# A change to a kernel

A Trainium2 kernel in raw Bass. Each change is traced through the code before it is run; then its result is given, and at the end why.

## The inputs

From the reference program:

~~~python
kernel_name = 'mk_macaron_d2_jaxref_r8_f5cf4f'
~~~

The reference program's inputs, by name, type and shape:

~~~text
L0_attn_x: float32 [16, 256, 128]
L0_attn_Wqa: float32 [128, 64]
L0_attn_Wqb: float32 [64, 128]
L0_attn_Wkva: float32 [128, 32]
L0_attn_Wkvb: float32 [32, 64]
L0_attn_Wout: float32 [128, 128]
L0_attn_bout: float32 [128]
L0_ffn_w_gate: float32 [352, 128]
L0_ffn_w_up: float32 [352, 128]
L0_ffn_w_down: float32 [128, 352]
L1_attn_Wqkv: float32 [128, 384]
L1_attn_bqkv: float32 [384]
L1_attn_Wout: float32 [128, 128]
L1_attn_bout: float32 [128]
L1_ffn_router_w: float32 [8, 128]
L1_ffn_w_gate: float32 [8, 128, 512]
L1_ffn_w_up: float32 [8, 128, 512]
L1_ffn_w_down: float32 [8, 512, 128]
~~~

## The kernel

This version passes the check below. Parts that the changes do not touch are left out, as marked.

~~~python
from contextlib import ExitStack
import numpy as np
import concourse.bass as bass
from concourse import mybir
F32 = mybir.dt.float32
BF16 = mybir.dt.bfloat16
I32 = mybir.dt.int32
ALU = mybir.AluOpType
ACT = mybir.ActivationFunctionType
AX = mybir.AxisListType
P = 128
D = 128
B, S = 16, 256
NT = B * S // P
EPS = 1e-5
I0 = 352
BLK = 16
NBX, NBH = D // BLK, I0 // BLK
HC = [(0, 128), (128, 128), (256, 96)]
EXPO, HALF = 0x7F800000, 0x00400000
MAGIC = 1.5 * 2.0 ** 22
NUDGE = 1.0 - 2.0 ** -22
H, DH = 16, 8
SL = 64
QL, KVL = 64, 32
NEG = -1e30
NE, FF = 8, 512
FC = FF // P
GT = 4
NG = NT // GT
DR = D + 1
RING = 4
NS = 72
TABLES = P + 2 * P + 3 * 384
assert NS % RING == 0 and NS >= (2 * NT * P + NE * (P - 1)) // P
CR = 2
ROUND = 1.5 * 2.0 ** 23
def ds(start, n):
    return slice(start, start + n) if isinstance(start, int) else bass.ds(start, n)
class Chain:
    def __init__(self, eng, sem):
        self.eng, self.sem, self.base, self.n = eng, sem, 0, 0
    def did(self, ins):
        ins.then_inc(self.sem, 1)
        self.n += 1
    def settle(self):
        self.wait_ge(self.sem, self.base + self.n)
    def wait_ge(self, sem, value):
        self.eng.wait_ge(sem, value)
    def run(self, ins):
        self.did(ins)
        self.settle()
    def enter(self, i, per_pass):
        self.start = self.base + self.n
        self.base, self.n, self.per_pass = self.start + i * per_pass, 0, per_pass
    def leave(self, passes):
        assert self.n == self.per_pass, (self.n, self.per_pass)
        self.base, self.n = self.start + passes * self.per_pass, 0
def quantise(nc, ch, src, t, cols, free=None, read=None):
# ... lines 60 to 64 left out
    v = nc.vector
    ch.run(v.tensor_reduce(amax, blocks, AX.X, ALU.max, apply_absolute_value=True))
    if free:
        ch.wait_ge(*free)
    ch.run(v.tensor_scalar(scale, amax, 1.0 / 6.0, 1e-12, ALU.mult, ALU.max))
    ch.run(v.reciprocal(inv, scale))
    ch.run(v.tensor_scalar(inv, inv, NUDGE * 2.0 ** 22, None, ALU.mult))
# ... lines 72 to 78 left out
    ch.run(v.tensor_scalar(mg.bitcast(I32), xn.bitcast(I32), 0x7FFFFFFF, None, ALU.bitwise_and))
    ch.run(v.tensor_scalar(mg, mg, MAGIC, None, ALU.max))
    return v.scalar_tensor_tensor(xn, xn, 2.0 ** -22, mg, ALU.mult, ALU.add)
def split_bias(v, ch, k):
    ch.did(v.memset(k.bias[:, :], 0.0))
    ch.run(v.tensor_copy(k.bpart[:, :], k.bload[:, :]))
    ch.did(v.tensor_copy(k.bias[0:1, :], k.bpart[0:1, :]))
    ch.run(v.tensor_tensor(k.bload[:, :], k.bload[:, :], k.bpart[:, :], ALU.subtract))
    ch.run(v.tensor_copy(k.bpart[:, :], k.bload[:, :]))
    ch.did(v.tensor_copy(k.bias[32:33, :], k.bpart[32:33, :]))
    ch.run(v.tensor_tensor(k.bload[:, :], k.bload[:, :], k.bpart[:, :], ALU.subtract))
    return v.tensor_copy(k.bias[64:65, :], k.bload[64:65, :])
QD = 6
def dequantise(nc, out, t, cols, minus, done):
    c = slice(*cols)
    b = slice(cols[0] // BLK, cols[1] // BLK)
    nb = (cols[1] - cols[0]) // BLK
    q = t["mg"][:, c]
    nc.gpsimd.tensor_tensor(q, t["xn"][:, c], t["mg"][:, c], ALU.subtract).then_inc(minus[0], 1)
    nc.gpsimd.wait_ge(*minus)
    nc.gpsimd.tensor_tensor(out[:, c].rearrange("p (n k) -> p n k", k=BLK), q.rearrange("p (n k) -> p n k", k=BLK),
                            t["scale"][:, b].unsqueeze(2).broadcast_to([P, nb, BLK]), ALU.mult).then_inc(done, 1)
class Stats:
    def __init__(self, k):
        self.k = k
        self.var = k.sem("variances_ready")
        self.std = k.sem("square_roots_ready")
        self.ready = k.sem("statistics_ready")
    def vector(self, eng, ch, phase):
        k, v = self.k, self.k.nc.vector
        me, ve, mo, vo = (k.bn[:, :, c] for c in (1, 2, 4, 5))
        ch.did(v.tensor_tensor(k.mean[:, :], me, mo, ALU.add))
        ch.did(v.tensor_tensor(k.nt[:, :], me, mo, ALU.subtract))
        ch.run(v.tensor_tensor(k.veps[:, :], ve, vo, ALU.add))
        ch.did(v.tensor_scalar(k.mean[:, :], k.mean[:, :], 0.5, None, ALU.mult))
        ch.did(v.tensor_scalar(k.veps[:, :], k.veps[:, :], 1.0 / D, EPS, ALU.mult, ALU.add))
        ch.run(v.tensor_tensor(k.nt[:, :], k.nt[:, :], k.nt[:, :], ALU.mult))
        v.scalar_tensor_tensor(k.veps[:, :], k.nt[:, :], 0.25, k.veps[:, :], ALU.mult, ALU.add).then_inc(self.var, 1)
        eng.wait_ge(self.std, phase + 1)
        ch.run(v.reciprocal(k.rstd[:, :], k.std[:, :]))
        ch.run(v.tensor_tensor(k.nt[:, :], k.rstd[:, :], k.rstd[:, :], ALU.mult))
        ch.run(v.tensor_tensor(k.nt[:, :], k.nt[:, :], k.veps[:, :], ALU.mult))
        ch.run(v.tensor_scalar(k.nt[:, :], k.nt[:, :], -0.5, 1.5, ALU.mult, ALU.add))
        ch.run(v.tensor_tensor(k.rstd[:, :], k.rstd[:, :], k.nt[:, :], ALU.mult))
        v.scalar_tensor_tensor(k.nmr[:, :], k.mean[:, :], -1.0, k.rstd[:, :], ALU.mult, ALU.mult).then_inc(self.ready, 1)
    def scalar(self, eng, phase):
        k = self.k
        eng.wait_ge(self.var, phase + 1)
        k.nc.scalar.activation(k.std[:, :], k.veps[:, :], ACT.Sqrt).then_inc(self.std, 1)
def bn_stats(k, tile):
    return k.nc.vector.bn_stats(k.bn[:, ds(tile, 1), :], k.X[:, ds(tile, 1), :])
def normalise(k, tile, out):
    return k.nc.vector.tensor_scalar(out, k.X[:, ds(tile, 1), :], k.mean[:, ds(tile, 1)],
                                     k.rstd[:, ds(tile, 1)], ALU.subtract, ALU.mult)
class Ffn:
    N = NT // 2
    XC, HC_, ALL = (0, 2 * D), (2 * D, 2 * D + 2 * I0), (0, 2 * D + 2 * I0)
# ... lines 136 to 153 left out
    def rounds(self, eng, fn, ch=None, per=0):
# ... lines 155 to 167 left out
    def cols(self, x, h):
        return self.ALL if x and h else self.XC if x else self.HC_
    def vector(self, eng, ch):
        k, v = self.k, self.k.nc.vector
        x0, q0 = self.x0, self.q0
        def fn(z, x, h, back):
            if h:
                eng.wait_ge(self.s_silu, x0 + z - 1)
# ... lines 176 to 181 left out
            quantise(k.nc, ch, k.xh, k.qt, self.cols(x, h), free,
                     (self.s_xn_read, x0 + z + 1) if x else None).then_inc(self.s_rounded, 1)
            if back:
                self.add(eng, z - 3)
        self.rounds(eng, fn, ch, QD)
        self.add(eng, self.N - 1)
    def add(self, eng, i):
        k, v = self.k, self.k.nc.vector
        eng.wait_ge(self.s_y_ps, self.x0 + i + 1)
        v.scalar_tensor_tensor(k.X[:, ds(2 * i, 2), :], k.PS[:, 7, 0:256].rearrange("p (a b) -> p a b", a=2),
                               0.5, k.X[:, ds(2 * i, 2), :], ALU.mult, ALU.add).then_inc(self.s_added, 1)
        eng.wait_ge(self.s_added, self.x0 + i + 1)
        for j in range(2):
            bn_stats(k, 2 * i + j)
    def gpsimd(self, eng, ch):
        k = self.k
        x0, q0 = self.x0, self.q0
        def fn(z, x, h, back):
            eng.wait_ge(self.s_rounded, q0 + z + 1)
            if x and (not isinstance(z, int) or z or self.run):
                eng.wait_ge(self.s_xqT_ps, x0 + z)
            if back or (h and self.run):
                eng.wait_ge(self.s_hqT_ps, x0 + z - 2)
            dequantise(k.nc, k.xhq, k.qt, self.cols(x, h), (self.s_minus, q0 + z + 1), self.s_scaled)
        self.rounds(eng, fn)
    def tensor(self, eng):
        k, t = self.k, self.k.nc.tensor
        x0, q0 = self.x0, self.q0
        def fn(z, x, h, back):
            eng.wait_ge(self.s_scaled, q0 + z + 1)
            if x:
                for j in range(2):
                    last = t.transpose(k.PS[:, 4, j * P:(j + 1) * P], k.xhq[:, j * D:(j + 1) * D], k.ident[:, :])
                last.then_inc(self.s_xqT_ps, 1)
            if h:
                for j in range(2):
                    for c, (o, w) in enumerate(HC):
                        o += 2 * D + j * I0
                        last = t.transpose(k.PS[0:w, 5 + j, c * P:(c + 1) * P], k.xhq[:, o:o + w], k.ident[:, :])
                last.then_inc(self.s_hqT_ps, 1)
            if x:
                eng.wait_ge(self.s_xqT, x0 + z + 1)
                if not isinstance(z, int) or z or self.run:
                    eng.wait_ge(self.s_h, x0 + z)
                for j in range(2):
                    for w, bank in ((0, 0), (1, 2)):
                        last = t.matmul(k.PS[:, bank + j, 0:I0], k.xqT[:, j * P:(j + 1) * P], k.wguT[:, w, :],
                                        start=True, stop=True)
                last.then_inc(self.s_gu_ps, 1)
            if h:
                eng.wait_ge(self.s_hqT, x0 + z - 1)
                if back:
                    eng.wait_ge(self.s_added, x0 + z - 2)
                for j in range(2):
                    for c, (o, w) in enumerate(HC):
                        last = t.matmul(k.PS[:, 7, j * D:(j + 1) * D], k.hqT[0:w, j, c, :], k.wdT[0:w, c, :],
                                        start=c == 0, stop=c == 2)
                last.then_inc(self.s_y_ps, 1)
        self.rounds(eng, fn)
    def scalar(self, eng):
        k, s = self.k, self.k.nc.scalar
        x0, n = self.x0, self.N
        def normalised(i):
            for j in range(2):
                ins = s.activation(k.xh[:, j * D:(j + 1) * D], k.X[:, ds(2 * i + j, 1), :].squeeze(1), ACT.Identity,
                                   bias=k.nmr[:, ds(2 * i + j, 1)], scale=k.rstd[:, ds(2 * i + j, 1)])
            ins.then_inc(self.s_xn, 1)
        eng.wait_ge(self.k.sem("statistics_ready"), self.phase + 1)
        normalised(0)
        def fn(z, x, h, back):
            if x:
                if not (isinstance(z, int) and z == n - 1):
                    eng.wait_ge(self.s_xn_read, x0 + z + 1)
                    normalised(z + 1)
                eng.wait_ge(self.s_xqT_ps, x0 + z + 1)
                if not isinstance(z, int) or z or self.run:
                    eng.wait_ge(self.s_gu_ps, x0 + z)
                s.activation(k.xqT[:, :], k.PS[:, 4, 0:256], ACT.Copy).then_inc(self.s_xqT, 1)
            if h:
                eng.wait_ge(self.s_hqT_ps, x0 + z - 1)
                if back:
                    eng.wait_ge(self.s_y_ps, x0 + z - 2)
                s.activation(k.hqT[:, :, 0:2, :].rearrange("p a b c -> p a (b c)"), k.PS[:, 5:7, 0:256], ACT.Copy)
                s.activation(k.hqT[0:96, :, 2, :], k.PS[0:96, 5:7, 256:384], ACT.Copy).then_inc(self.s_hqT, 1)
            if x:
                eng.wait_ge(self.s_gu_ps, x0 + z + 1)
                if not isinstance(z, int) or z or self.run:
                    eng.wait_ge(self.s_h, x0 + z)
                s.activation(k.sg[:, :, :], k.PS[:, 0:2, 0:I0], ACT.Silu).then_inc(self.s_silu, 1)
        self.rounds(eng, fn)
class Attention:
    def __init__(self, k, run, low_rank):
        self.k, self.low, self.run = k, low_rank, run
        self.b0 = run * B
        name = "attn"
        self.KH = 8 if low_rank else H
        self.KP = self.KH * SL // P
        self.GV = 4 if low_rank else H
        self.W = D + (self.KH + self.GV) * DH
        self.NK0 = P if low_rank else S
        self.scale = DH ** -0.5 if low_rank else float(np.float32(1.0 / np.sqrt(D)))
        self.s_xn = k.sem(name + "_xn")
        self.s_xnT_ps = k.sem(name + "_xnT_ps")
        self.s_xnT = k.sem(name + "_xnT")
        self.s_low_ps = k.sem(name + "_low_ps")
        self.s_low = k.sem(name + "_low")
        self.s_proj_ps = k.sem(name + "_proj_ps")
        self.s_r = k.sem(name + "_r")
        self.s_v = k.sem(name + "_v")
        self.s_rope = k.sem(name + "_rope")
        self.s_split_q = k.sem(name + "_split_q")
        self.s_split_k = k.sem(name + "_split_k")
        self.s_kT = k.sem(f"attn_kT{run}")
        self.s_qT = k.sem(f"attn_qT{run}")
        self.s_go = k.sem("attn_go")
        self.s_nat_ps = k.sem(name + "_nat_ps")
        self.s_nat_read = k.sem(name + "_nat_read")
        self.s_m = k.sem(name + "_m")
        self.s_mT_ps = k.sem(name + "_mT_ps")
        self.s_mrow = k.sem(name + "_mrow")
        self.s_mput = k.sem(f"attn_mput{run}")
        self.s_s_ps = k.sem(name + "_s_ps")
        self.s_p = k.sem(name + "_p")
        self.s_pv = k.sem(name + "_pv")
        self.s_heads = k.sem(name + "_heads")
        self.s_back_ps = k.sem(name + "_back_ps")
        self.s_o = k.sem(name + "_o")
        self.s_oT_ps = k.sem(name + "_oT_ps")
        self.s_oT = k.sem(name + "_oT")
        self.s_y_ps = k.sem(name + "_y_ps")
        self.s_added = k.sem(name + "_added")
        self.s_zero = k.sem(name + "_zero")
        self.s_pool = k.sem(name + "_pool")
        self.before, self.bank, self.cleared = None, 2, None
    ORDER = [(0, "x"), (3, "s", 5), (0, "xT"), (1, "nat", 0), (3, "s", 6), (2, "mT"), (3, "pv", 2), (0, "low"),
             (1, "nat", 1), (3, "s", 7), (0, "proj"), (1, "nat", 2), (3, "pv", 3), (3, "evac", 1), (2, "s", 0),
             (1, "nat", 3), (0, "rope"), (2, "s", 1), (3, "back"), (1, "nat", 4), (3, "norm"), (0, "split", 0),
             (2, "s", 2), (2, "pv", 0), (1, "nat", 5), (0, "split", 1), (2, "s", 3), (0, "stk", 0), (1, "nat", 6),
             (3, "oT"), (2, "s", 4), (2, "pv", 1), (2, "evac", 0), (0, "stk", 1), (1, "nat", 7), (3, "y"),
             (1, "max"), (3, "add")]
    BUFFERED = ("xT", "proj", "s", "nat", "back")
    SMALL = ("low", "mT", "oT", "y")
    STEPS, FIRST, PASSES = B + 3, 6, 3
    def read(self, name, a, b):
        return {"s": (self.s_p, 8 * b + a + 1), "nat": (self.s_nat_read, 8 * b + a + 1),
                "back": (self.s_o, b + 1), "xT": (self.s_xnT, b + 1),
                "proj": (self.s_r, b + 1), "low": (self.s_low, b + 1), "mT": (self.s_mrow, b + 1),
                "oT": (self.s_oT, b + 1), "y": (self.s_added, b + 1)}[name]
    def users(self, t, names):
        for stage, name, *arg in self.ORDER:
            if name in names and (name != "low" or self.low):
                if not isinstance(t, int) or 0 <= t - stage - self.b0 < B:
                    yield name, arg[0] if arg else 0, t - stage
    def walk(self, eng, fn, ch=None, per=0):
        turn = 0
        def step(t, phase):
            nonlocal turn
            pairs, small = ([u for d in (2, 1) for u in self.users(t - d, names)] for names in (self.BUFFERED, self.SMALL))
            for stage, name, *arg in self.ORDER:
                b, a = t - stage, arg[0] if arg else 0
                if isinstance(t, int) and not 0 <= b - self.b0 < B:
                    continue
                self.before = self.cleared = None
                if name in self.BUFFERED:
                    self.bank = 2 + 2 * (turn % 3)
                    if len(pairs) >= 3:
                        self.before = self.read(*pairs[-3])
                    if name == "back":
                        self.back = self.bank
                    pairs.append((name, a, b))
                    turn += 1
                elif name in self.SMALL and (name != "low" or self.low):
                    if small:
                        self.cleared = self.read(*small[-1])
                    small.append((name, a, b))
                fn(name, a, b, (phase - stage) % 3)
        for t in range(self.FIRST):
            step(self.b0 + t, t)
        with eng.Fori(0, self.PASSES) as j:
            if ch:
                ch.enter(j, 3 * per)
            for i in range(3):
                step(3 * j + (self.b0 + self.FIRST + i), self.FIRST + i)
            if ch:
                ch.leave(self.PASSES)
        for t in range(self.FIRST + 3 * self.PASSES, self.STEPS):
            step(self.b0 + t, t)
    @staticmethod
    def later(b, n=1):
        return not isinstance(b, int) or b >= n
    def nat_cols(self):
        return [(S, P), (0, S)] if self.low else [(0, S), (S, S)]
    def s_cols(self):
        return [(P, 0, S), (0, P, P)] if self.low else [(0, 0, S), (S, 0, S)]
    def masks(self, transposed):
        k, two = self.k, lambda x: x.rearrange("p (b c) -> p b c", b=2)
        if not self.low:
            return [(lambda b: b[:, P:P + 192], k.band[:, 0:192]), (lambda b: b[:, 192:384], k.band[:, 192:384])]
        if transposed:
            return [(lambda b: two(b[:, 0:2 * P])[:, :, 0:64], two(k.causal_s[:, 0:P])),
                    (lambda b: b[:, 0:2 * P], k.causal_s[:, P:3 * P])]
        return [(lambda b: b[:, P:3 * P], k.causal_n[:, 0:2 * P]),
                (lambda b: two(b[:, P:3 * P])[:, :, 64:P], two(k.causal_n[:, 2 * P:3 * P]))]
    def masked(self, t, transposed):
        k = self.k
        for e, (cols, table) in enumerate(self.masks(transposed)):
            for u in range(2):
                rows = slice(SL * u, SL * u + SL)
                last = t.matmul(cols(k.PS[:, self.bank + u, :]), k.eye2[rows, e, :], table[rows], start=False,
                                stop=e == 1, skip_group_check=True)
        return last
    def tensor(self, eng):
        k, t = self.k, self.k.nc.tensor
        KP = self.KP
        eng.wait_ge(self.s_zero, 4 * self.run + 4)
        eng.wait_ge(self.s_pool, self.run + 1)
        def fn(name, a, b, p):
            if self.before:
                eng.wait_ge(*self.before)
            if self.cleared:
                eng.wait_ge(*self.cleared)
            if name == "xT":
                eng.wait_ge(self.s_xn, b + 1)
                for j in range(2):
                    last = t.transpose(k.PS[:, self.bank, j * P:(j + 1) * P], k.xn[:, j, :], k.ident[:, :])
                last.then_inc(self.s_xnT_ps, 1)
            elif name == "low" and self.low:
                eng.wait_ge(self.s_xnT, b + 1)
                t.matmul(k.PS[0:QL + KVL, 1, 0:S], k.wa[:, :], k.xnT[:, :], start=True,
                         stop=True).then_inc(self.s_low_ps, 1)
            elif name == "proj":
                if self.low:
                    eng.wait_ge(self.s_low, b + 1)
                else:
                    eng.wait_ge(self.s_xnT, b + 1)
                for j in range(2):
                    tok = slice(j * P, (j + 1) * P)
                    if self.low:
                        t.matmul(k.PS[:, self.bank + j, 0:D], k.low[0:QL, tok], k.wb[0:QL, 0:D], start=True, stop=True)
                        last = t.matmul(k.PS[:, self.bank + j, D:D + 96], k.low[QL:QL + KVL, tok],
                                        k.wb[QL:QL + KVL, D:D + 96], start=True, stop=True)
                    else:
                        t.matmul(k.PS[:, self.bank + j, 0:3 * D], k.xnT[:, tok], k.wqkv[:, :], start=True, stop=False)
                        last = t.matmul(k.PS[:, self.bank + j, 0:3 * D], k.onesb[:, :], k.bias[:, 0:3 * D],
                                        start=False, stop=True)
                last.then_inc(self.s_proj_ps, 1)
            elif name == "nat":
                if a == 0:
                    eng.wait_ge(self.s_kT, 32 * (b - self.b0 + 1))
                    eng.wait_ge(self.s_qT, 32 * (b - self.b0 + 1))
                for j, (c, n) in enumerate(self.nat_cols()):
                    for u in range(2):
                        rows = slice(SL * u, SL * u + SL)
                        kg = (2 * a + u) // 4 if self.low else a
                        t.matmul(k.PS[:, self.bank + u, c:c + n], k.qT[p][rows, a, j * P:(j + 1) * P],
                                 k.kT[p][rows, kg, 0:n], start=j == 0, stop=False, skip_group_check=True)
                self.masked(t, False).then_inc(self.s_nat_ps, 1)
            elif name == "mT":
                eng.wait_ge(self.s_m, b + 1)
                bank = k.PS[0:32, 1, :].bitcast(BF16)
                for j in range(2):
                    last = t.transpose(bank[:, j * P:(j + 1) * P], k.mh[:, j, :], k.identb[:, :])
                last.then_inc(self.s_mT_ps, 1)
            elif name == "s":
# ... lines 446 to 453 left out
                self.masked(t, True).then_inc(self.s_s_ps, 1)
            elif name == "pv":
                eng.wait_ge(self.s_p, 8 * b + 2 * a + 2)
                if a == 0:
                    eng.wait_ge(self.s_v, b + 1)
                    if self.later(b):
                        eng.wait_ge(self.s_heads, 2 * b)
                if a == 2:
# ... lines 462 to 469 left out
                last.then_inc(self.s_pv, 1)
            elif name == "back":
                eng.wait_ge(self.s_heads, 2 * b + 2)
                for j in range(2):
                    for g in range(4):
                        last = t.transpose(k.PS[:, self.bank + j, g * P:(g + 1) * P], k.heads[:, g, j * P:(j + 1) * P],
                                           k.ident[:, :])
                last.then_inc(self.s_back_ps, 1)
            elif name == "oT":
                eng.wait_ge(self.s_o, b + 1)
                for j in range(2):
                    last = t.transpose(k.PS[:, 1, j * P:(j + 1) * P], k.o[:, j, :], k.ident[:, :])
                last.then_inc(self.s_oT_ps, 1)
            elif name == "y":
                eng.wait_ge(self.s_oT, b + 1)
                wo, bo = (k.wout0, k.bias[:, 3 * D:4 * D]) if self.low else (k.wout1, k.bias[:, 4 * D:5 * D])
                for j in range(2):
                    y = k.PS[:, 1, j * D:(j + 1) * D]
                    t.matmul(y, k.oT[:, j * P:(j + 1) * P], wo[:, :], start=True, stop=False)
                    last = t.matmul(y, k.onesb[:, :], bo, start=False, stop=True)
                last.then_inc(self.s_y_ps, 1)
        self.walk(eng, fn)
    def scalar(self, eng):
        k, s = self.k, self.k.nc.scalar
        def fn(name, a, b, p):
            if name == "xT":
                eng.wait_ge(self.s_xnT_ps, b + 1)
                if self.later(b):
                    eng.wait_ge(self.s_low_ps if self.low else self.s_proj_ps, b)
                s.activation(k.xnT[:, :], k.PS[:, self.bank, 0:S], ACT.Copy).then_inc(self.s_xnT, 1)
            elif name == "low" and self.low:
                eng.wait_ge(self.s_low_ps, b + 1)
                if self.later(b):
                    eng.wait_ge(self.s_proj_ps, b)
                s.activation(k.low[:, :], k.PS[0:QL + KVL, 1, 0:S], ACT.Copy).then_inc(self.s_low, 1)
            elif name == "proj":
                eng.wait_ge(self.s_proj_ps, b + 1)
                if self.later(b):
                    eng.wait_ge(self.s_split_q, b)
                    eng.wait_ge(self.s_split_k, b)
                    eng.wait_ge(self.s_v, b)
                s.activation(k.r0[:, :, 0:self.W], k.PS[:, self.bank:self.bank + 2, 0:self.W],
                             ACT.Copy).then_inc(self.s_r, 1)
            elif name == "mT":
                eng.wait_ge(self.s_mT_ps, b + 1)
                if self.later(b, self.b0 + 1):
                    eng.wait_ge(self.s_mput, 64 * (b - self.b0))
                s.activation(k.mrow[:, :], k.PS[0:32, 1, 0:P].bitcast(BF16), ACT.Copy).then_inc(self.s_mrow, 1)
            elif name == "s":
                eng.wait_ge(self.s_s_ps, 8 * b + a + 1)
                if a % 2 == 0 and (a >= 4 or self.later(b)):
                    eng.wait_ge(self.s_pv, 4 * b + a // 2 - 1)
                w = S + self.NK0
                s.activation(k.pt[:, a % 4, :, 0:w], k.PS[:, self.bank:self.bank + 2, 0:w], ACT.Exp,
                             scale=self.scale).then_inc(self.s_p, 1)
            elif name == "evac":
                eng.wait_ge(self.s_pv, 4 * b + 2 * a + 2)
                if a == 0 and self.later(b):
                    eng.wait_ge(self.s_back_ps, b)
                s.activation(k.heads[:, 2 * a:2 * a + 2, :], k.PS[:, 0, :].rearrange("p (g t) -> p g t", g=2),
                             ACT.Copy).then_inc(self.s_heads, 1)
            elif name == "oT":
                eng.wait_ge(self.s_oT_ps, b + 1)
                if self.later(b):
                    eng.wait_ge(self.s_y_ps, b)
                s.activation(k.oT[:, :], k.PS[:, 1, 0:S], ACT.Copy).then_inc(self.s_oT, 1)
        self.walk(eng, fn)
    def vector(self, eng, ch):
        k, v = self.k, self.k.nc.vector
        low, n = self.low, H + self.KH
        v.memset(k.qs[:, :, :].bitcast(F32), 0.0).then_inc(self.s_zero, 1)
        v.memset(k.vt[:, :, :, :], 0.0).then_inc(self.s_zero, 1)
        v.memset(k.v[2], 0.0).then_inc(self.s_zero, 1)
        eng.wait_ge(self.s_zero, 4 * self.run + 3)
        ch.did(v.memset(k.vt[:, :, :, DH:DH + 1], 1.0))
        v.memset(k.v[2][:, :, :, DH:DH + 1], 1.0).then_inc(self.s_zero, 1)
        qs = k.qs[:, :, :].rearrange("p a (h s d) -> p (a h) s d", s=8, d=DH)
        dq = k.dq[:, :, :, :].rearrange("p a h c -> p (a h) c")
        r0 = k.r0[:, :, 0:n * DH].rearrange("p a (h c) -> p a h c", c=DH)
        r1 = k.r1[:, :].rearrange("p (a h c) -> p a h c", a=2, c=DH)
        r = r1 if low else r0
        def fn(name, a, b, p):
            if name == "x":
                if self.later(b):
                    eng.wait_ge(self.s_xnT_ps, b)
                for j in range(2):
                    last = normalise(k, 2 * (b - self.b0) + j, k.xn[:, j, :])
                last.then_inc(self.s_xn, 1)
            elif name == "rope" and low:
                eng.wait_ge(self.s_r, b + 1)
                if self.later(b):
                    eng.wait_ge(self.s_split_k, b)
                for j in range(2):
                    cs = k.cos[:, j, :].unsqueeze(1).broadcast_to([P, n, DH])
                    sn = k.sin[:, j, :].unsqueeze(1).broadcast_to([P, n, DH])
                    ch.did(v.tensor_tensor(k.rc[:, j, :, :], r0[:, j], cs, ALU.mult))
                    ch.did(v.tensor_tensor(k.rs[:, j, :, :], r0[:, j], sn, ALU.mult))
                ch.settle()
                rc, rs, rr = (x.rearrange("p a h c -> p (a h) c") for x in (k.rc[:, :, :, :], k.rs[:, :, :, :], r1))
                ch.did(v.tensor_tensor(rr[:, :, 0::2], rc[:, :, 0::2], rs[:, :, 1::2], ALU.subtract))
                v.tensor_tensor(rr[:, :, 1::2], rc[:, :, 1::2], rs[:, :, 0::2], ALU.add).then_inc(self.s_rope, 1)
            elif name == "split" and a == 0:
                if low:
                    ch.settle()
                    eng.wait_ge(self.s_rope, b + 1)
                else:
                    eng.wait_ge(self.s_r, b + 1)
                if self.later(b, self.b0 + 1):
                    eng.wait_ge(self.s_qT, 32 * (b - self.b0))
                for j in range(2):
                    ch.did(v.tensor_copy(qs[:, j * H:(j + 1) * H, 0:3, :],
                                         r[:, j, 0:H, :].unsqueeze(2).broadcast_to([P, H, 3, DH])))
                ch.settle()
                for j in range(2):
                    ch.did(v.tensor_tensor(k.dq[:, j], r[:, j, 0:H, :], qs[:, j * H:(j + 1) * H, 0, :], ALU.subtract))
                ch.settle()
            elif name == "split":
                ch.run(v.tensor_copy(qs[:, :, 3:6:2, :], dq.unsqueeze(2).broadcast_to([P, 2 * H, 2, DH])))
                v.tensor_tensor(qs[:, :, 4, :], dq, qs[:, :, 3, :], ALU.subtract).then_inc(self.s_split_q, 1)
            elif name == "nat":
                eng.wait_ge(self.s_nat_ps, 8 * b + a + 1)
                two = k.PS[:, self.bank:self.bank + 2, :]
                if low:
                    out = k.m3.rearrange("p (u a) c -> p u a c", u=2)[:, :, a, :]
                    src = two[:, :, 0:3 * P].rearrange("p u (c x) -> p u c x", x=P)
                else:
                    out = k.m[:, :, :].rearrange("p j (u a) -> p u j a", u=2)[:, :, :, a]
                    src = two.rearrange("p u (j x) -> p u j x", j=2)
                v.tensor_reduce(out, src, AX.X, ALU.max).then_inc(self.s_nat_read, 1)
            elif name == "max":
                eng.wait_ge(self.s_nat_read, 8 * b + 8)
                if low:
                    ch.did(v.tensor_copy(k.m[:, 0, :], k.m3[:, :, 2]))
                    ch.run(v.tensor_tensor(k.m[:, 1, :], k.m3[:, :, 0], k.m3[:, :, 1], ALU.max))
                if self.later(b):
                    eng.wait_ge(self.s_mT_ps, b)
                m = k.m[:, :, :].rearrange("p j (u a) -> p (j u) a", u=2)
                mh = k.mh.rearrange("p j (u i a) -> p (j u) i a", u=2, i=2)
                ch.run(v.tensor_scalar(mh[:, :, 0, :], m, -1.0, None, ALU.mult))
                v.scalar_tensor_tensor(mh[:, :, 1, :], m, -1.0, mh[:, :, 0, :], ALU.mult,
                                       ALU.subtract).then_inc(self.s_m, 1)
            elif name == "norm":
                eng.wait_ge(self.s_back_ps, b + 1)
                if self.later(b):
                    eng.wait_ge(self.s_oT_ps, b)
                o = k.PS[:, self.back:self.back + 2, :].rearrange("p a (h c) -> p (a h) c", c=32)
                ch.run(v.reciprocal(k.den[:, :], o[:, :, 8]))
                v.tensor_tensor(k.o[:, :, :].rearrange("p a (h c) -> p (a h) c", c=DH), o[:, :, 0:DH],
                                k.den[:, :].unsqueeze(2).broadcast_to([P, 2 * H, DH]), ALU.mult).then_inc(self.s_o, 1)
            elif name == "add":
                eng.wait_ge(self.s_y_ps, b + 1)
                v.tensor_tensor(k.X[:, ds(2 * (b - self.b0), 2), :], k.X[:, ds(2 * (b - self.b0), 2), :],
                                k.PS[:, 1, 0:S].rearrange("p (a c) -> p a c", a=2), ALU.add).then_inc(self.s_added, 1)
                eng.wait_ge(self.s_added, b + 1)
                for j in range(2):
                    bn_stats(k, 2 * (b - self.b0) + j)
        self.walk(eng, fn, ch, (5 + 2 if low else 0) + 4 + 1 + 1 + 1)
    def gpsimd(self, eng, ch):
        k, g = self.k, self.k.nc.gpsimd
        KH, GV = self.KH, self.GV
        ch.run(g.memset(k.ks[:, :, :].bitcast(F32), 0.0))
        ks = k.ks[:, :, 0:KH * SL].rearrange("p a (h s d) -> p a h s d", s=8, d=DH)
        for j in range(2):
            ins = g.memset(ks[:, j, :, 6, 0:2], 1.0)
            if j == 0:
                ch.did(ins)
            else:
                ins.then_inc(self.s_pool, 1)
        ch.run(g.memset(k.gone[:, :], 1.0))
        eng.wait_ge(self.s_pool, self.run + 1)
        eng.wait_ge(self.s_zero, 4 * self.run + 4)
        def copy(out, x):
            return g.tensor_tensor(out, x, k.gone[:, :].unsqueeze(2).unsqueeze(3).broadcast_to(list(x.shape)), ALU.mult)
        dk = k.dk[:, 0:2 * KH * DH].rearrange("p (a h c) -> p a h c", a=2, c=DH)
        rv = k.r0[:, :, D + KH * DH:D + (KH + GV) * DH].rearrange("p a (g c) -> p a g c", c=DH)
        if self.low:
            rk = k.r1[:, :].rearrange("p (a h c) -> p a h c", a=2, c=DH)[:, :, H:H + KH, :]
        else:
            rk = k.r0[:, :, D:2 * D].rearrange("p a (h c) -> p a h c", c=DH)
        def fn(name, a, b, p):
            if name == "split" and a == 0:
                if self.low:
                    eng.wait_ge(self.s_rope, b + 1)
                else:
                    eng.wait_ge(self.s_r, b + 1)
                if self.later(b, self.b0 + 1):
                    eng.wait_ge(self.s_kT, 32 * (b - self.b0))
                for j in range(2):
                    ch.did(copy(ks[:, j, :, 2:5, :], rk[:, j].unsqueeze(2).broadcast_to([P, KH, 3, DH])))
                ch.settle()
                ch.run(g.tensor_tensor(dk, rk, ks[:, :, :, 2, :], ALU.subtract))
                for j in range(2):
                    ch.did(copy(ks[:, j, :, 0:6:5, :], dk[:, j].unsqueeze(2).broadcast_to([P, KH, 2, DH])))
                ch.settle()
                g.tensor_tensor(ks[:, :, :, 1, :], dk, ks[:, :, :, 0, :], ALU.subtract).then_inc(self.s_split_k, 1)
            elif name == "stk" and a == 0:
                eng.wait_ge(self.s_r, b + 1)
                if self.later(b, 3):
                    eng.wait_ge(self.s_pv, 4 * (b - 2))
                copy(k.v[p][:, :, 0:GV, 0:DH], rv).then_inc(self.s_v, 1)
        self.walk(eng, fn, ch, 5)
    def sync(self, sp):
        k = self.k
        def fn(name, a, b, p):
            if name == "stk":
                if self.later(b, 3):
                    sp.wait_ge(self.s_s_ps, 8 * (b - 2))
                    sp.sem_inc(self.s_go, 1)
                sp.wait_ge((self.s_split_k, self.s_split_q)[a], b + 1)
                sp.sem_inc(self.s_go, 1)
                src, dst, n, done = ((k.ks, k.kT[p], self.KP, self.s_kT), (k.qs, k.qT[p], 8, self.s_qT))[a]
                for j in range(2):
                    sp.dma_start_transpose(dst[:, 0:n, j * P:(j + 1) * P], src[:, j, 0:n * P]).then_inc(done, 16)
            if name == "mT":
                sp.wait_ge(self.s_mrow, b + 1)
                for u in range(2):
                    for i in range(2):
                        r = 16 * u + 8 * i
                        row = SL * u + 48 + i
                        sp.dma_start(k.qT[p][row:row + 1, :, :], k.mrow[r:r + 8, :]).then_inc(self.s_mput, 16)
        self.walk(sp, fn)
class Moe:
    def __init__(self, k, name, run):
        self.k, self.run = k, run
        self.s_xn = k.sem(name + "_xn")
        self.s_xnT_ps = k.sem(name + "_xnT_ps")
        self.s_xnT = k.sem(name + "_xnT")
        self.s_lg_ps = k.sem(name + "_lg_ps")
        self.s_lg = k.sem(name + "_lg")
        self.s_top = k.sem(name + "_top")
        self.s_e = k.sem(name + "_e")
        self.s_mask = k.sem(name + "_mask")
        self.s_rank_ps = k.sem(name + "_rank_ps")
        self.s_eid = k.sem(name + "_eid")
        self.s_row = k.sem(name + "_row")
        self.s_xT_ps = k.sem(name + "_xT_ps")
# ... lines 706 to 722 left out
    def tensor(self, eng):
        k, t = self.k, self.k.nc.tensor
        def transposes(g, u):
            eng.wait_ge(self.s_xn, g + 1)
            for j in range(GT):
                last = t.transpose(k.PS[:, u, j * P:(j + 1) * P], k.xn4[:, u, j, :], k.ident[:, :])
            last.then_inc(self.s_xnT_ps, 1)
        def logits(g, u):
            eng.wait_ge(self.s_xnT, g + 1)
            eng.wait_ge(self.s_top, g - 1 + CR)
            for j in range(GT):
                last = t.matmul(k.PS[:, 2 + u, j * NE:(j + 1) * NE], k.xnTg[:, u, j * P:(j + 1) * P], k.rw[:, :],
                                start=True, stop=True)
            last.then_inc(self.s_lg_ps, 1)
# ... lines 737 to 751 left out
        def expert(n):
            return t.value_load(k.eid[0:1, ds(n, 1)], min_val=0, max_val=NE - 1)
        def xT(n, r, before, back):
            eng.wait_ge(self.s_ld[r], self.ld0 + 16 * before + 16)
            if back:
                eng.wait_ge(self.s_xT, n - 1)
            t.transpose(k.PS[:, 7 * (r % 2), 0:P], k.xs[:, r, 0:D], k.ident[:, :]).then_inc(self.s_xT_ps, 1)
        def up(n, p, w, e):
            if w == 0:
                eng.wait_ge(self.s_xT, n + 1)
                eng.wait_ge(self.s_silu, n - 1 + CR)
            else:
                eng.wait_ge(self.s_h, n - 1 + CR)
            t.matmul(k.PS[:, 1 + 2 * p + w, :], k.xTs[:, p, :], k.wgu[:, w, ds(e, 1), :].squeeze(1),
                     start=True, stop=True).then_inc((self.s_gate_ps, self.s_up_ps)[w], 1)
        xT(0, 0, 0, False)
        xT(1, 1, 0, False)
        e0 = expert(0)
        up(0, 0, 0, e0)
        up(0, 0, 1, e0)
        with eng.Fori(0, NS // RING) as m:
            e1 = expert(RING * m + 1)
            for u in range(RING):
# ... lines 775 to 781 left out
                up(i + 1, 1 - p, 1, e1)
                xT(i + 2, (u + 2) % RING, m + (u + 2) // RING, True)
                if u == 0:
                    e = expert(i)
# ... lines 786 to 793 left out
    def scalar(self, eng):
# ... lines 795 to 802 left out
        eng.sem_inc(self.s_hT, CR)
        def xT(n, p, back):
            eng.wait_ge(self.s_xT_ps, n + 1)
            if back:
                eng.wait_ge(self.s_up_ps, n - 1)
            s.activation(k.xTs[:, p, :], k.PS[:, 7 * p, 0:P], ACT.Copy).then_inc(self.s_xT, 1)
        def silu(n, p):
            eng.wait_ge(self.s_gate_ps, n + 1)
            eng.wait_ge(self.s_h, n - 1 + CR)
            s.activation(k.sgs[:, p, :], k.PS[:, 1 + 2 * p, :], ACT.Silu).then_inc(self.s_silu, 1)
        xT(0, 0, False)
        xT(1, 1, False)
        silu(0, 0)
        with eng.Fori(0, NS // RING) as m:
            for u in range(RING):
# ... lines 818 to 821 left out
                s.activation(k.hTs[:, p, :], k.PS[:, 5, :], ACT.Copy).then_inc(self.s_hT, 1)
                xT(i + 2, p, True)
    def vector(self, eng, ch):
        k, v = self.k, self.k.nc.vector
        for s, n in ((self.s_top, CR), (self.s_h, CR), (self.s_y, CR)):
            eng.sem_inc(s, n)
        def tokens(g, u):
            for j in range(GT):
                last = normalise(k, g * GT + j, k.xn4[:, u, j, :])
            last.then_inc(self.s_xn, 1)
        def copied(g, u):
            eng.wait_ge(self.s_lg_ps, g + 1)
            v.tensor_copy(k.lg[:, ds(g * GT, GT), :],
                          k.PS[:, 2 + u, 0:GT * NE].rearrange("p (a b) -> p a b", b=NE)).then_inc(self.s_top, 1)
# ... lines 836 to 845 left out
        def rows(m):
            for u in range(RING):
                t = RING * m + u
                if not isinstance(m, int):
                    eng.wait_ge(self.s_sc[u], self.sc0 + 32 * m)
                for r in range(2):
                    normalise(k, t, k.xr[:, u, r, 0:D])
                v.tensor_copy(k.xr[:, u, :, D].bitcast(I32), k.dest[:, :, ds(t, 1)].squeeze(2))
                v.tensor_copy(k.ix[:, u, :], k.pos[:, :, ds(t, 1)].squeeze(2)).then_inc(self.s_row, 1)
# ... lines 855 to 857 left out
        def h(n, p):
            eng.wait_ge(self.s_silu, n + 1 + CR)
            eng.wait_ge(self.s_up_ps, n + 1)
            eng.wait_ge(self.s_hT_ps, n - 1 + CR)
            v.tensor_tensor(k.hs[:, p, :], k.sgs[:, p, :], k.PS[:, 2 + 2 * p, :], ALU.mult).then_inc(self.s_h, 1)
        def tiles(m):
            for u in range(RING):
                i, p = RING * m + u, u % 2
                h(i + 1, 1 - p)
                eng.wait_ge(self.s_y_ps, i + 1 + CR)
                if not isinstance(m, int) or self.run:
                    eng.wait_ge(self.s_st[u], self.st0 + 16 * m)
                v.tensor_copy(k.ys[:, u, :], k.PS[:, 6, 0:D]).then_inc(self.s_y, 1)
# ... lines 871 to 874 left out
        with eng.Fori(0, NG // RING) as m:
            for u in range(RING):
                eng.wait_ge(self.s_ga[u], self.ga0 + 16 * m + 16)
                t0 = (RING * m + u) * GT
                for r, sem in ((0, self.s_half), (1, self.s_added)):
                    for j in range(GT):
                        x = k.X[:, ds(t0 + j, 1), :].squeeze(1)
                        v.scalar_tensor_tensor(x, k.yr[:, u, j, r, :], k.wt[:, r, ds(t0 + j, 1)], x,
                                               ALU.mult, ALU.add).then_inc(sem, 1)
                    eng.wait_ge(sem, t0 + GT)
                for j in range(GT):
                    bn_stats(k, t0 + j)
    def route(self, eng, ch):
        k, v = self.k, self.k.nc.vector
        lg, ex, oh, kk = k.lg[:, :, :], k.ex[:, :, :], k.oh, k.key[:, :, :]
        def bc(x):
            return x.unsqueeze(2).broadcast_to([P, NT, NE])
        ch.run(v.tensor_reduce(k.mx[:, :], lg, AX.X, ALU.max))
        v.tensor_tensor(lg, lg, bc(k.mx[:, :]), ALU.subtract).then_inc(self.s_lg, 1)
        eng.wait_ge(self.s_e, 1)
        iota = k.iota[:, :].unsqueeze(1).broadcast_to([P, NT, NE])
        src = ex
        for r in range(2):
            ch.run(v.tensor_reduce(k.top[:, r, :], src, AX.X, ALU.max))
            ch.run(v.tensor_tensor(kk, src, bc(k.top[:, r, :]), ALU.is_lt))
            ch.run(v.tensor_scalar(kk, kk, float(NE), None, ALU.mult))
            ch.run(v.tensor_tensor(kk, kk, iota, ALU.add))
            ch.run(v.tensor_reduce(k.mx[:, :], kk, AX.X, ALU.min))
            ch.run(v.tensor_tensor(oh[:, r, :, :], iota, bc(k.mx[:, :]), ALU.is_equal))
            if r == 0:
                ch.run(v.scalar_tensor_tensor(k.ex2[:, :, :], oh[:, 0, :, :], -2.0, ex, ALU.mult, ALU.add))
                src = k.ex2[:, :, :]
        chosen = k.chosen[:, :].rearrange("p (t e) -> p t e", e=NE)
        v.tensor_tensor(chosen, oh[:, 0, :, :], oh[:, 1, :, :], ALU.add).then_inc(self.s_mask, 1)
        ch.run(v.tensor_tensor(k.mx[:, :], k.top[:, 0, :], k.top[:, 1, :], ALU.add))
        ch.run(v.reciprocal(k.mx[:, :], k.mx[:, :]))
        ch.run(v.tensor_scalar(k.mx[:, :], k.mx[:, :], 0.5, None, ALU.mult))
# ... lines 912 to 919 left out
        while d < NT:
            ch.did(v.tensor_copy(b[:, 0:d, :], a[:, 0:d, :]))
            ch.run(v.tensor_tensor(b[:, d:, :], a[:, d:, :], a[:, 0:NT - d, :], ALU.add))
            a, b, d = b, a, 2 * d
        nt, e0, e1 = k.small[:, 0, :], k.small[:, 1, :], k.small[:, 2, :]
        ch.run(v.tensor_scalar(nt, a[:, NT - 1, :], P - 1.0, 1.0 / P, ALU.add, ALU.mult))
        ch.run(v.tensor_scalar(nt, nt, -(0.5 - 1.0 / 256), ROUND, ALU.add, ALU.add))
        ch.run(v.tensor_scalar(nt, nt, ROUND, None, ALU.subtract))
        ch.run(v.tensor_copy(e0, nt))
        for d in (1, 2, 4):
            ch.did(v.tensor_copy(e1[:, 0:d], e0[:, 0:d]))
            ch.run(v.tensor_tensor(e1[:, d:], e0[:, d:], e0[:, 0:NE - d], ALU.add))
            e0, e1 = e1, e0
        ends = e0[0:1, :].unsqueeze(1).broadcast_to([1, NS + 2, NE])
        tile = k.tiles[0:1, :].unsqueeze(2).broadcast_to([1, NS + 2, NE])
        ch.run(v.tensor_tensor(k.cmp[0:1, :, :], tile, ends, ALU.is_ge))
        ch.run(v.tensor_reduce(k.eidf[0:1, :], k.cmp[0:1, :, :], AX.X, ALU.add))
        v.tensor_scalar(k.eid[0:1, :], k.eidf[0:1, :], NE - 1.0, None, ALU.min).then_inc(self.s_eid, 1)
        ch.run(v.tensor_tensor(e1, e0, nt, ALU.subtract))
        ch.run(v.tensor_scalar(e1, e1, float(P), None, ALU.mult))
        s = a[:, :, :]
        ch.run(v.tensor_tensor(s, s, tot, ALU.subtract))
        ch.run(v.tensor_tensor(s, s, k.PS[:, 2, 0:NT * NE].rearrange("p (t e) -> p t e", e=NE), ALU.add))
        ch.run(v.tensor_tensor(s, s, e1.unsqueeze(1).broadcast_to([P, NT, NE]), ALU.add))
        for r in range(2):
            ch.run(v.tensor_tensor(kk, s, oh[:, r, :, :], ALU.mult))
            ch.run(v.tensor_reduce(k.top[:, r, :], kk, AX.X, ALU.add))
        ch.run(v.tensor_copy(k.pos[:, :, :], k.top[:, :, :]))
    def gpsimd(self, eng, ch):
# ... lines 949 to 984 left out
class Core:
    def __init__(self, nc, ctx):
        self.nc, self.ctx, self.sems = nc, ctx, {}
        def sb(name, shape, dt=F32):
            return ctx.enter_context(nc.sbuf_tensor(name, shape, dt))
        self.X = sb("X", [P, NT, D])
# ... lines 991 to 1012 left out
        self.xnT, self.low = sb("xnT", [P, S]), sb("low", [QL + KVL, S])
# ... lines 1014 to 1031 left out
        self.heads = self.wraw[:, 0:1024].rearrange("p (g t) -> p g t", g=4)
        self.o, self.oT = sb("o", [P, 2, D]), sb("oT", [P, S])
        self.rw, self.wgu = sb("rw", [P, NE]), sb("wgu", [P, 2, NE, FF])
        self.wdn = sb("wdn", [P, NE, FC, D])
# ... lines 1036 to 1038 left out
        self.chosen, self.before = sb("chosen", [P, NT * NE], BF16), sb("before", [P, P], BF16)
# ... lines 1040 to 1051 left out
        self.slots = nc.dram_tensor("slots", ((NS + RING) * P, DR), F32, kind="Internal").ap()
        self.outs = nc.dram_tensor("outs", ((2 * NT + RING) * P, D), F32, kind="Internal").ap()
        self.PS = ctx.enter_context(nc.psum_tensor("PS", [P, 8, 512], F32))
    def sem(self, name):
        if name not in self.sems:
            self.sems[name] = self.ctx.enter_context(self.nc.semaphore(name))
        return self.sems[name]
NPH = 6
def build(nc, a, out):
    with ExitStack() as ctx:
# ... lines 1062 to 1066 left out
        s_vec, s_pool, s_masks = k.sem("vector_chain"), k.sem("pool_chain"), k.sem("masks_ready")
# ... lines 1068 to 1073 left out
        ENGINES = 4
        NLOAD = 24
        def ended(eng, i):
            eng.drain().then_inc(s_phase, 1)
            eng.wait_ge(s_phase, ENGINES * (i + 1))
# ... lines 1079 to 1082 left out
            def load(dst, src):
                nonlocal n
                sp.dma_start(dst, src).then_inc(s_w if n < NW_FIRST else s_w2, 16)
                n += 1
            def empty_slots():
                sl = k.slots.rearrange("(n p) d -> n p d", p=P)
                for i in range(0, NS + RING, RING):
                    sp.dma_start(sl[i:i + RING].rearrange("n p d -> p n d"),
                                 k.empty[:, :].rearrange("p (n d) -> p n d", d=DR)).then_inc(s_slots, 16)
# ... lines 1092 to 1140 left out
        def _(pool):
            nc.gpsimd.memset(k.wraw[:, :], 0.0).then_inc(s_wz, 1)
            nc.gpsimd.memset(k.bload[:, :], 0.0).then_inc(s_bz, 1)
            pool.wait_ge(s_wr, 1)
            dequantise(nc, k.wq, k.qt, (0, k.NW), (s_wm, 1), s_wq)
            ch = Chain(pool, s_pool)
            for i, ph in enumerate(kinds):
                if isinstance(ph, Moe):
                    pool.wait_ge(s_slots, (ph.run + 1) * 16 * (NS + RING) // RING)
                ph.gpsimd(pool, ch)
                ended(pool, i)
# ... lines 1152 to 1179 left out
        def _(act):
            for i, ph in enumerate(kinds):
                stats.scalar(act, i)
                ph.scalar(act)
                ended(act, i)
# ... lines 1185 to 1203 left out
NW_FIRST = 6 + 1 + 2
NW_LOADS = 7 + 9 + 2 + 6 + NE
_SHAPE = (B, S, D)
def kernel(**inputs):
# ... lines 1208 to 1223 left out
    up, low = _np.triu(_np.full((P, P), NEG, f), 1), _np.tril(_np.full((P, P), NEG, f), -1)
# ... lines 1225 to 1229 left out
    arrays["iota"] = _np.tile(_np.arange(NE, dtype=f), (P, 1))
# ... lines 1231 to 1241 left out
    args = {n: nc.dram_tensor(f"in_{n}", x.shape, _mybir.dt.from_np(x.dtype), kind="ExternalInput").ap()
            for n, x in arrays.items()}
    out = nc.dram_tensor("out_0", (B * S, D), _mybir.dt.float32, kind="ExternalOutput").ap()
# ... lines 1245 to 1248 left out
~~~

## The check

Each version is built for the chip and then run in the instruction-level simulator with its race detector on. The run must end, and the outputs must be finite and agree with the reference within bounds. A version can fail by a data race, a semaphore race, a deadlock, NaN or inf, wrong values, a read of memory that it has not written, or a refusal by the build. The simulator fills memory that was never written with NaN and refuses most reads of bytes that still belong to an earlier tile.

## Change 1, to the kernel above

~~~diff
--- before.py
+++ after.py
@@ -313,15 +313,15 @@
         self.s_zero = k.sem(name + "_zero")
         self.s_pool = k.sem(name + "_pool")
         self.before, self.bank, self.cleared = None, 2, None
-    ORDER = [(0, "x"), (3, "s", 5), (0, "xT"), (1, "nat", 0), (3, "s", 6), (2, "mT"), (3, "pv", 2), (0, "low"),
-             (1, "nat", 1), (3, "s", 7), (0, "proj"), (1, "nat", 2), (3, "pv", 3), (3, "evac", 1), (2, "s", 0),
-             (1, "nat", 3), (0, "rope"), (2, "s", 1), (3, "back"), (1, "nat", 4), (3, "norm"), (0, "split", 0),
-             (2, "s", 2), (2, "pv", 0), (1, "nat", 5), (0, "split", 1), (2, "s", 3), (0, "stk", 0), (1, "nat", 6),
-             (3, "oT"), (2, "s", 4), (2, "pv", 1), (2, "evac", 0), (0, "stk", 1), (1, "nat", 7), (3, "y"),
-             (1, "max"), (3, "add")]
+    ORDER = [(4, "s", 5), (1, "xT"), (2, "nat", 0), (4, "s", 6), (3, "mT"), (4, "pv", 2), (1, "low"),
+             (2, "nat", 1), (4, "s", 7), (1, "proj"), (2, "nat", 2), (4, "pv", 3), (4, "evac", 1), (3, "s", 0),
+             (2, "nat", 3), (1, "rope"), (4, "back"), (4, "norm"), (3, "s", 1), (2, "nat", 4), (1, "split", 0),
+             (3, "s", 2), (3, "pv", 0), (2, "nat", 5), (1, "split", 1), (3, "s", 3), (1, "stk", 0), (2, "nat", 6),
+             (0, "x"), (4, "oT"), (3, "s", 4), (3, "pv", 1), (3, "evac", 0), (1, "stk", 1), (2, "nat", 7), (4, "y"),
+             (2, "max"), (4, "add")]
     BUFFERED = ("xT", "proj", "s", "nat", "back")
     SMALL = ("low", "mT", "oT", "y")
-    STEPS, FIRST, PASSES = B + 3, 6, 3
+    STEPS, FIRST, PASSES = B + 4, 7, 3
     def read(self, name, a, b):
         return {"s": (self.s_p, 8 * b + a + 1), "nat": (self.s_nat_read, 8 * b + a + 1),
                 "back": (self.s_o, b + 1), "xT": (self.s_xnT, b + 1),
@@ -587,6 +587,8 @@
                 ch.run(v.tensor_copy(qs[:, :, 3:6:2, :], dq.unsqueeze(2).broadcast_to([P, 2 * H, 2, DH])))
                 v.tensor_tensor(qs[:, :, 4, :], dq, qs[:, :, 3, :], ALU.subtract).then_inc(self.s_split_q, 1)
             elif name == "nat":
+                if a == 0 and self.later(b):
+                    eng.wait_ge(self.s_m, b)
                 eng.wait_ge(self.s_nat_ps, 8 * b + a + 1)
                 two = k.PS[:, self.bank:self.bank + 2, :]
                 if low:
~~~

### Trace

1. The diff, in order.
   - `ORDER`: every stage number rises by one, except that of `(0, "x")`, which moves from the front to just before `oT`. `back` and `norm` move ahead of `s 1` and `nat 4`. This touches `xn`, the rotating PSUM pairs in banks 2-7, and slots `p` of `kT`, `qT` and `v`.
   - `STEPS, FIRST, PASSES`: 19, 6, 3 becomes 20, 7, 3.
   - `vector`, `nat`: a new wait `s_m >= b` before `nat 0` when `later(b)`. It concerns `m` and `m3`.

2. Trip counts, with B = 16. The prologue covers t = 0..6, the loop covers 7..15 and the tail runs 16..19. In the loop, stage 4 gives b = 3..11 and stage 0 gives b = 7..15, all inside 0..15. Symbolic steps skip the range test, so this was needed. `x` runs at b = 0..6 in the prologue and 7..15 in the loop; at t = 16 it is skipped. Stage 4 ends at b = 15, t = 19. `users(t - 2)` at t = 7 looks at step 5, where stage 4 has b = 1 and exists. Every block therefore runs 16 times.

3. Does the bank rotation close over the loop? A full step has xT, proj, eight `s`, eight `nat` and `back`, which is 19 turns. Three steps make 57, divisible by 3, so `2 + 2 * (turn % 3)` repeats on each pass. Phases 7, 8, 9 also repeat modulo 3. In the prologue, step 0 has no buffered entry and step 1 has xT(0) and proj(0). In step 2, xT(1) takes turn 2, and nat(0,0) takes turn 3 with `pairs[-3]` = xT(0), the true last user of its bank.

4. The slots. `stk` uses `(phase - 1) % 3` at phase b+1, `nat` `(phase - 2) % 3` at b+2, and `s` stage 3 or 4 at b+3 or b+4. All give b % 3 for run 0, and run 1 uses (b - 16) % 3 consistently. `stk(b)` overwrites what b-3 used. `sp.wait_ge(self.s_s_ps, 8 * (b - 2))` asks for all eight `s` of b-3, the last of which is `(4, "s", 7)` at step b+1, ahead of `stk` in the list. With b = 3 it asks for 8, supplied by s(0,7) in step 4. The `v` write waits `s_pv >= 4 * (b - 2)`; pv(b-3,3) is also early in step b+1. These distances equal the old ones because both ends moved by one stage.

5. `x` and `xn`. `x(b)` is written late in step b, and `xT(b)` reads it early in step b+1 behind `eng.wait_ge(self.s_xn, b + 1)`. Can x(b) overwrite data still being read? It waits `s_xnT_ps >= b`, and xT(b-1) is the second entry of step b on the tensor engine. For b = 1, the vector engine waits for 1, supplied by xT(0) in step 1, which needs only s_xn = 1 from step 0. There is one writer and one reader, and no cycle. The `xn` allocation is in the left-out lines of `__init__`, so aliasing of it cannot be judged.

6. Moved `back` and `norm`. The buffered order around them is proj, nat2, s0, nat3, back, s1, nat4, s2.
   - back waits for nat2 by `s_nat_read`, which vector reaches before `norm`.
   - s1 waits for s0, nat4 for nat3.
   - s2 waits for back through `s_o >= b + 1`.
   - `back` needs `s_heads` at 2b+2, from `evac 1`, earlier than s0 on scalar.
   - `norm` needs back and `s_oT_ps >= b`, which is oT of the previous step.

   On vector, `norm` now stands before `nat 4`, while tensor needs nothing from nat4 before `back`. The head-of-line waits always point backwards in the list. `self.back` is saved at `back` and nothing replaces it before `norm`, so the read hits the correct pair.

7. Single bank 1. The order stays mT, low, oT, y. Each waits for the reader of the previous one through `cleared`; mT of the next step waits for `s_added` of the y before. At step 1, `low(0)` has an empty `small` list, which is right because nothing has used bank 1 in the phase.

8. What order did the old place of `x` carry? Vector issued max(b-1), then x, and the `s_xn` increment led through tensor's xT and nat0 to `s_nat_ps`, which vector waited on. That ordered the last `scalar_tensor_tensor` of `max`, which reads `k.m`, before the next nat's write. Now x precedes `max`, so that path is gone. The new wait asks `s_m >= b`, and `s_m` is raised by exactly that last instruction once per b. For b = 1 it needs 1, from max(0) in step 2; nat(1,0) is in step 3. For run 1, b = 16 needs 16, already reached. In run 0, `m3` is read by instructions before it under `ch.run`, and the rewrite of `k.m` by max(b) follows nat0 behind the same wait.

9. Did other vector buffers lean on the same path?
   - `mh`: max waits `s_mT_ps >= b`, which follows `s_m`.
   - `den` and `o`: norm waits `s_oT_ps >= b`, which follows `s_o`.
   - `dq` and `qs`: split 0 waits `s_qT >= 32 * (b - b0)`, which follows `s_split_q` through sync.
   - `rc`, `rs`: split 0 settles the chain and waits `s_rope`.
   - `r1`: its gpsimd reader is covered by `s_split_k`; the vector reads of it in split 0 end in `ch.settle()`.
   - `X`: add(b) touches tiles 2b and 2b+1, read by x(b) four steps earlier with `s_xn`, xT and y between. Its own bn_stats wait on `s_added`.
   - `bn` tiles are disjoint within the phase.

   None is left open.

10. Chain counts. `x` adds no `did`. Vector per step in run 0 is rope 5, split 4 and 1, max 2 and 1, norm 1, total 14, equal to the argument; run 1 has 7. rope's unsettled `did` is now followed by norm's `ch.run`, whose wait includes it. gpsimd stays at 5, its split entries only shifted.

11. Scalar buffers. xnT(b) waits for low(b-1) or proj(b-1), both in step b. r0(b) waits `s_split_q`, `s_split_k` and `s_v` at b, all of step b. The `pt` waits use `s_pv` with the old relative order. The lines inside tensor's `s` and `pv` are partly left out; the relative order of their producers (mT, stk, s, pv) is unchanged in the list.

12. Weighing. The loop bounds, bank rotation and slots agree. The riskiest new access is nat(b,0) overwriting `m` while max(b-1) may still read it, and `eng.wait_ge(self.s_m, b)` closes that. What remains is an alias or an implied order in the unprinted lines. The forecast is that the version passes.

Verdict before the run: it passes the check (chance of passing: 88 in 100).

### Result

The version passed the check. It also gave the right result on a Trainium2 chip.

## Why change 1 passed

A near version failed with a data race:

~~~text
RaceCondition: Single-core race (core 0)
WRITE(m) without proper synchronization with prior op READ(m) which is DVE instruction #1541, but this WRITE is only synchronized with DVE instructions through #1540.
Prior Instruction I-4835 : DVE TensorScalarPtr wait:S[vector_chain]>=588 out=[dt.bfloat16@hqT_set+8:[[1536, 128], [16, 4], [1, 8]]] in=[dt.float32@m_set:[[32, 128], [1, 32]], -1, dt.bfloat16@hqT_set:[[1536, 128], [16, 4], [1, 8]]] op0=AluOpType.mult reverse0=False op1=AluOpType.subtract reverse1=False apply_transpose=False is_tensor_scalar_addr=False is_scalar_tensor_tensor=True is_tensor_tensor_scan=False negate_second_output=False  update:S[attn_m]++1
[cut]
~~~

From that version to this one:

~~~diff
--- before.py
+++ after.py
@@ -588,4 +588,6 @@
                 v.tensor_tensor(qs[:, :, 4, :], dq, qs[:, :, 3, :], ALU.subtract).then_inc(self.s_split_q, 1)
             elif name == "nat":
+                if a == 0 and self.later(b):
+                    eng.wait_ge(self.s_m, b)
                 eng.wait_ge(self.s_nat_ps, 8 * b + a + 1)
                 two = k.PS[:, self.bank:self.bank + 2, :]
~~~

In the kernel before the change `max(b-1)` came before the next step's `x`. The next `xT` waits for `s_xn`, and `nat` follows it on the tensor engine. Vector's wait on `s_nat_ps` therefore also covered the last `scalar_tensor_tensor` of `max`, which reads `k.m`.

The new `ORDER` runs each `xT` one step after its `x`, so the `x` that feeds the `xT` ahead of `nat(b, 0)` is issued before `max(b-1)`, which ends that cover. With blocks and steps counted from the start of a run (from `b0`), `max(0)` runs in step 2 and `nat(1, 0)` in step 3. There xT(2) waits on an `x` issued before `max(0)`, and the bank wait is on `nat(0, 6)`. No `add` exists before step 4. From b = 3 on, `add`'s own wait on `s_added` stands between `max(b-1)` and `nat(b, 0)`. So b = 1 and 2, in the branch where `nat` writes `k.m` directly, depended on the new line.

The near version lacks only `eng.wait_ge(self.s_m, b)`. Its message names a WRITE(m) against the read in DVE #1541, the instruction with `update:S[attn_m]++1`, with the write synchronized only through #1540. The write is not named; likely it is the `tensor_reduce` of `nat` in the non-low branch. The rule comes from the message and the code: between two Vector compute instructions, a later write needs a wait or an explicit drain that covers the earlier read. `s_m` is raised by exactly that read.

The trace in hindsight. The forecast was right. Step 8 decided it: it found the lost path from `max` through `s_xn` to `s_nat_ps` and the line that replaces it, as the near version's message confirms. It did not see that `add` covers b of 3 and above, so the exposure lies at b = 1 and 2.

Step 9 is false for the second run: "add(b) touches tiles 2b and 2b+1"; the code uses `2 * (b - self.b0)`, so b = 16 touches tiles 0 and 1. Its conclusion stands.

Steps 8 and 10 took run 0 as the low-rank one, which rests on left-out lines of `build`. Step 5's doubt about aliasing of `xn`, and step 11's about the partly left-out `s` and `pv`, are settled for the simulator by the pass.

To carry over. When a software pipeline's order list is changed, check for each moved block which earlier instruction on its engine its semaphore increment happened to cover, and test this in the first steps, where later stages whose waits would hide the loss do not yet run.
